# A change to a kernel

A Trainium2 kernel in raw Bass. Each change is traced through the code before it is run; then its result is given, and at the end why.

## The kernel

This version passes the check below. Parts that the changes do not touch are left out, as marked.

~~~python
from contextlib import ExitStack
import numpy as np
import concourse.bass as bass
from concourse import mybir
ALU = mybir.AluOpType
ACT = mybir.ActivationFunctionType
F32 = mybir.dt.float32
F32R = mybir.dt.float32r
I32 = mybir.dt.int32
AX_X = mybir.AxisListType.X
P = 128
# ... lines 12 to 18 stand in the diff
TYPES = 3
FFNS = NS + 2
UF = F // 2
UT = UF // P
UNITS = FFNS * F // UF
TPF = F // P
SLOTS = FFNS * TPF
LAG = 2
NU = 4
TT = T // P
# ... lines 29 to 35 stand in the diff
    0.5: ["mod_hidden"], 1.5: ["soma"], 2.5: ["mod", "gate_hidden"], 3.5: ["gate_logits"], 4.5: ["wgate"],
    24.5: ["tgate"], 27.5: ["out"], 31.5: ["turn"],
}
PLAN_SCALAR = {
    1: ["mod_hidden"], 2: ["soma"], 3: ["mod"], 4: ["gate_exp"], 5: ["wgate"],
    23.5: ["temp_hi"], 25: ["tgate"], 26: ["sg_hi"], 29: ["ln_sqrt"], 32: ["turn"], 33.5: ["x2_hi"],
# ... lines 42 to 56 left out
def from_slot(plan, first, head):
    return {**head, **{k: names for k, names in plan.items() if k >= first}}
FIRST_PLANS = {
    "sync": from_slot(PLAN_SYNC, 8, {5: ["mod"], 6: ["modb0", "modb1"]}),
    "tensor": from_slot(PLAN_TENSOR, 8, {2.5: ["mod_hidden"], 3.5: ["soma"], 4.5: ["mod"], 5.5: ["wgate"]}),
    "scalar": from_slot(PLAN_SCALAR, 8, {0.5: ["x_hi"], 1.5: ["ctx_hi"], 3: ["mod_hidden"], 4: ["soma"], 5: ["mod"],
                                         6: ["wgate"]}),
    "vector": from_slot(PLAN_VECTOR, 7.5, {0.5: ["ctx_scan", "x_lo"], 2: ["ctx_lo"], 3.5: ["mod_hidden_lo"],
# ... lines 65 to 72 stand in the diff
AUX_BANKS = {"mod_hidden": (0,), "mod": (1,), "gate_hidden": (0,), "gate_logits": (0,)}
GATING = {"gate_hidden", "gate_logits", "gate_exp", "gate_part", "gate_spread", "gate_max", "gate_soft",
          "mix0", "mix1", "mix2", "mix3", "store"}
def later(count):
# ... lines 77 to 90 left out
def build(nc, x, w_ctx, params, types_row, types_all, shared_wi, shared_wo, expert_wi, expert_wo,
          gate_w1, out):
    mod_scratch = nc.dram_tensor("mod_scratch", [D, T], F32, kind="Internal").ap()
    with ExitStack() as ctx:
        def sb(name, shape, dt=F32):
            return ctx.enter_context(nc.sbuf_tensor(name, shape, dt))
        def sem(name):
            return ctx.enter_context(nc.semaphore(name))
        def sems(name, n):
            return [sem(f"{name}{i}") for i in range(n)]
# ... lines 101 to 108 left out
        wc_hi = sb("wc_hi", [P, W_ALL], F32R)
        wc_lo = sb("wc_lo", [P, W_ALL], F32R)
# ... lines 111 to 116 left out
        x2 = sb("x2", [P, 2, CT, T])
        x2_hi = sb("x2_hi", [P, 2, CT, T], F32R)
        x2_lo = sb("x2_lo", [P, 2, CT, T], F32R)
        xt = sb("xt", [P, CT, T])
# ... lines 121 to 124 left out
        ctxt = sb("ctxt", [P, CT, T])
        temporal = sb("temporal", [P, CT, T])
        soma = sb("soma", [P, CT, T])
        gates = sb("gates", [P, CT, T])
        trace = sb("trace", [P, CT, T])
        modh = sb("modh", [P, T])
        modh_hi = sb("modh_hi", [P, T], F32R)
        modh_lo = sb("modh_lo", [P, T], F32R)
        mod = sb("mod", [D, T])
        modb = sb("modb", [P, 2, 2, T])
        normed = sb("normed", [P, TT, E])
        ident = sb("ident", [P, P])
        ones = sb("ones", [P, P])
# ... lines 138 to 152 left out
        g = sb("g", [P, 4])
        stats = sb("stats", [P, TT, 6])
        meanvar = sb("meanvar", [P, TT, 2])
        std = sb("std", [P, TT])
# ... lines 157 to 175 stand in the diff
        wo_hi_ready = sem("wo_hi_ready")
        wi_ready = sem("wi_ready")
        wo_ready = sem("wo_ready")
        up_done = sem("up_done")
# ... lines 180 to 184 left out
        aux_ready = sems("aux_ready", 2)
        aux_free = sems("aux_free", 2)
# ... lines 187 to 196 left out
        mod_ready = sem("mod_ready")
        mod_stored = sem("mod_stored")
        modb_loaded = sems("modb_loaded", 2)
# ... lines 200 to 216 left out
        x2_ready = sem("x2_ready")
# ... lines 218 to 228 left out
        open_hidden = sem("open_hidden")
        open_modh = sem("open_modh")
        open_mod = sem("open_mod")
        open_modded = sem("open_modded")
# ... lines 233 to 238 stand in the diff
        open_in_dve = sem("open_in_dve")
        open_trace = sem("open_trace")
        open_sum = sem("open_sum")
        open_temp_hi = sem("open_temp_hi")
        open_temp_split = sem("open_temp_split")
        open_tgate = sem("open_tgate")
        open_tsig = sem("open_tsig")
# ... lines 246 to 249 left out
        open_stats = sem("open_stats")
        open_meanvar = sem("open_meanvar")
        open_std = sem("open_std")
# ... lines 253 to 259 stand in the diff
        def y_at(i, parity):
            return 4 if i == 1 and parity else i
# ... lines 262 to 269 stand in the diff
            return par[:, c + i:c + i + 1]
        def drive(eng, mixture, beside):
            ctx_uses, gating_uses = (6, 6), (2, 0)
# ... lines 273 to 277 left out
            def run(b, parity, p, last):
# ... lines 279 to 305 left out
        def _(sp):
            expert = {}
            def load_wi(b, u):
                b, u, count, buf = unit_of(b, u)
                if later(count - 1):
                    sp.wait_ge(wi_ready, count - 1)
                sp.dma_start(raw_wi[:, buf, :], source(shared_wi, expert_wi, b, u)).then_inc(wi_loaded[buf], 16)
            def load_wo(b, u):
                b, u, count, buf = unit_of(b, u)
                if later(count - 1):
                    sp.wait_ge(wo_ready, count - 1)
                sp.dma_start(raw_wo[:, buf, :], source(shared_wo, expert_wo, b, u)).then_inc(wo_loaded[buf], 16)
            def source(shared, experts, b, u):
                ffn, half = u // 2, u % 2
                if ffn < NS:
                    return shared[ffn, half]
                if (ffn, half) == (NS, 0) and shared is shared_wi:
                    at = b if isinstance(b, int) else bass.ds(b, 1)
# ... lines 324 to 327 left out
            def load_x(m):
                if later(m * 2):
                    sp.wait_ge(x2_ready, m * 2)
                row = x[m] if isinstance(m, int) else x[bass.ds(m, 1)].rearrange("o p f -> (o p) f")
                sp.dma_start(xt[:, :, :].rearrange("p c t -> p (c t)"), row).then_inc(x_loaded, 16)
# ... lines 333 to 338 left out
            def beside(step, k, p):
# ... lines 340 to 342 left out
                elif step == "mod":
                    sp.wait_ge(mod_ready, n + 1)
                    sp.dma_start(mod_scratch, mod[:, :]).then_inc(mod_stored, 16)
                elif step.startswith("modb"):
                    q = int(step[-1])
                    if q == 0:
                        sp.wait_ge(mod_stored, n * 16 + 16)
                    if q >= 2:
                        sp.wait_ge(ema_in, (n - 1) * (2 * D) + 4 * (q - 1))
                    sp.dma_start(modb[:, q % 2, :, :], mod_scratch[2 * q:2 * q + 2, :].partition_broadcast(P))\
                        .then_inc(modb_loaded[q % 2], 16)
                elif step == "store":
                    sp.wait_ge(mixed, f * 8 + 8)
                    row = out[f] if isinstance(f, int) else out[bass.ds(f, 1)].rearrange("o p f -> (o p) f")
# ... lines 357 to 364 stand in the diff
            load_wi(0, 0)
            load_wo(0, 0)
            load_wi(0, 1)
# ... lines 368 to 376 stand in the diff
            sp.wait_ge(open_sum, D * CT)
            sp.dma_start(gw1[:, :, :].rearrange("p k e -> p (k e)"), gate_w1).then_inc(gw1_loaded, 16)
            sp.wait_ge(types_loaded, 32)
# ... lines 380 to 384 left out
            sp.wait_ge(out_stored, B * 16)
        @block.tensor
        def _(pe):
            def product(ps, w_hi, w_lo, x_hi, x_lo, start, stop):
                pe.matmul(ps, w_hi, x_hi, start=start, stop=False)
                pe.matmul(ps, w_hi, x_lo, start=False, stop=False)
                return pe.matmul(ps, w_lo, x_hi, start=False, stop=stop)
            def up(b, k, parity):
# ... lines 393 to 397 left out
                ps = ps_up[k % NU][:, :]
                for c in range(CT):
                    at = slice(c * UF + j * P, c * UF + (j + 1) * P)
# ... lines 401 to 403 left out
            def down(b, k):
# ... lines 405 to 409 left out
                for c in range(CT):
                    at = slice(j * E + c * P, j * E + (c + 1) * P)
# ... lines 412 to 415 left out
                    mm = product(ps_down[c][:, :], wo_hi[:, u % 2, at], wo_lo[:, u % 2, at], hid_hi[:, k % NU, :],
                                 hid_lo[:, k % NU, :], k % TPF == 0, k % TPF == TPF - 1)
                mm.then_inc(down_done, 1)
            def mixture(b, k, parity, last):
                if k + LAG < SLOTS:
                    up(b, k + LAG, parity)
# ... lines 422 to 428 stand in the diff
                    for i, (w, xh, xl) in enumerate(terms):
                        at = slice(w + m * P, w + (m + 1) * P)
                        mm = product(ps_aux[m][:, :], wc_hi[:, at], wc_lo[:, at], xh, xl, i == 0, i == len(terms) - 1)
                    mm.then_inc(aux_ready[m], 1)
            def beside(step, k, p):
                n, f = p.n, p.f
# ... lines 435 to 441 stand in the diff
                        pe.wait_ge(aux_free[0], p.aux[0]["mod_hidden"])
                    for c in range(CT):
                        at = slice(W_N1 + c * P, W_N1 + (c + 1) * P)
                        mm = product(ps_aux[0][:, :], wc_hi[:, at], wc_lo[:, at], xg_hi[:, c, :], xg_lo[:, c, :],
                                     c == 0, c == CT - 1)
                    mm.then_inc(aux_ready[0], 1)
                elif step == "mod":
# ... lines 449 to 463 stand in the diff
                        bank = t // 2
                        if t % 2 == 0:
                            if later(p.aux[bank]["out"]):
                                pe.wait_ge(aux_free[bank], p.aux[bank]["out"])
                        for c in range(CT):
                            tok = slice(t * P, (t + 1) * P)
                            at = slice(W_OUT + c * E, W_OUT + (c + 1) * E)
                            mm = product(ps_aux[bank][:, (t % 2) * E:(t % 2 + 1) * E], xg_hi[:, c, tok],
                                         xg_lo[:, c, tok], wc_hi[:, at], wc_lo[:, at], c == 0, c == CT - 1)
                        if t % 2 == 1:
                            mm.then_inc(aux_ready[bank], 1)
                elif step == "turn":
                    pe.wait_ge(normed_ready, n)
                    for c in range(CT):
# ... lines 478 to 481 left out
                        mm.then_inc(aux_ready[c], 1)
                elif step == "gate_hidden":
# ... lines 484 to 489 left out
                    mm.then_inc(aux_ready[0], 1)
                elif step == "gate_logits":
# ... lines 492 to 497 left out
                    mm.then_inc(aux_ready[0], 1)
            def context(ps, w, xh, xl, start, stop, m=0):
                at = slice(w + m * P, w + (m + 1) * P)
                return product(ps, wc_hi[:, at], wc_lo[:, at], xh, xl, start, stop)
            def fill(place):
                for _ in range(FILLERS[place]):
                    pe.matmul(ps_aux[1][:, 0:P], ones[:, :], ones[:, :], start=True, stop=True)
            def opening():
                pe.wait_ge(consts_ready, 1)
                fill("x")
                pe.wait_ge(wc_ready[0], 1)
                pe.wait_ge(x_ready, 1)
# ... lines 510 to 534 stand in the diff
                        pe.wait_ge(open_diag, at + 1)
                        pe.wait_ge(open_trace, at + 1)
                        pe.matmul(ps_down[c][:, :], diag[:, at * P:(at + 1) * P],
                                  open_traces[d % len(open_traces)][:, c, :], start=(d == 0), stop=(d == D - 1))\
                            .then_inc(open_sum, 1)
                for m in range(CT):
                    for c in range(CT):
                        pe.wait_ge(open_temp_split, c + 1)
# ... lines 543 to 548 stand in the diff
                        for c in range(CT):
                            tok = slice((2 * h + t) * P, (2 * h + t + 1) * P)
                            at = slice(W_OUT + c * E, W_OUT + (c + 1) * E)
                            mm = product(ps_up[h][:, t * E:(t + 1) * E], xg_hi[:, c, tok], xg_lo[:, c, tok],
                                         wc_hi[:, at], wc_lo[:, at], c == 0, c == CT - 1)
                    mm.then_inc(open_out, 1)
                pe.wait_ge(ident_loaded, 16)
                for h in range(2):
# ... lines 557 to 562 left out
                    mm.then_inc(open_turn, 1)
# ... lines 564 to 571 left out
        def _(act):
            def hi(out_ap, in_ap):
                return act.activation(out_ap, in_ap, ACT.Copy)
            def both(t):
                return t[:, :, :].rearrange("p c t -> p (c t)")
            def wi_round(b, u):
                b, u, count, buf = unit_of(b, u)
                act.wait_ge(wi_loaded[buf], b * (UNITS // 2 * 16) + 16 * (u // 2 + 1))
                if later(count * UT - UT):
                    act.wait_ge(up_done, count * UT - UT)
                hi(wi_hi[:, buf, :], raw_wi[:, buf, :]).then_inc(wi_hi_ready, 1)
            def wo_round(b, u):
# ... lines 584 to 587 left out
                hi(wo_hi[:, buf, :], raw_wo[:, buf, :]).then_inc(wo_hi_ready, 1)
            def relu(b, k):
# ... lines 590 to 592 left out
                act.activation(hid_hi[:, k % NU, :], ps_up[k % NU][:, :], ACT.Relu).then_inc(hid_hi_ready, 1)
            def read_out(b, ffn, parity):
# ... lines 595 to 599 left out
                for c in range(CT):
                    scale = wa_now[:, 0:1] if ffn == NS else 1.0
# ... lines 602 to 615 left out
            def beside(step, k, p):
                n, f = p.n, p.f
                if step in ("x_hi", "next_x_hi"):
                    m = n + (step == "next_x_hi")
                    act.wait_ge(x_loaded, m * 16 + 16)
                    hi(both(xg_hi), both(xt)).then_inc(x_hi_ready, 1)
                elif step in ("ctx_hi", "next_ctx_hi"):
                    m = n + (step == "next_ctx_hi")
                    act.wait_ge(ctx_ready, m * 2 + 2)
                    hi(both(ct_hi), both(ctxt)).then_inc(ctx_hi_ready, 1)
                elif step == "soma":
                    for c in range(CT):
                        act.wait_ge(aux_ready[c], p.aux[c]["soma"] + 1)
                        act.activation(soma[:, c, :], ps_aux[c][:, :], ACT.Gelu, bias=col(C_BSOMA, c))\
                            .then_inc(aux_free[c], 1)
                elif step == "mod_hidden":
                    act.wait_ge(aux_ready[0], p.aux[0]["mod_hidden"] + 1)
                    act.activation(modh[:, :], ps_aux[0][:, :], ACT.Gelu, bias=col(C_BN1)).then_inc(aux_free[0], 1)
                    act.wait_ge(aux_free[0], p.aux[0]["mod_hidden"] + 1)
                    hi(modh_hi[:, :], modh[:, :]).then_inc(modh_hi_ready, 1)
                elif step == "mod":
                    act.wait_ge(aux_ready[1], p.aux[1]["mod"] + 1)
                    act.activation(mod[:, :], ps_aux[1][0:D, :], ACT.Sigmoid, bias=par[0:D, C_BN2:C_BN2 + 1])\
                        .then_inc(aux_free[1], 1)
                    act.wait_ge(aux_free[1], p.aux[1]["mod"] + 1)
                    act.nop().then_inc(mod_ready, 1)
                elif step in ("wgate", "tgate"):
                    bias = {"wgate": C_BG, "tgate": C_BTEMP}[step]
                    for c in range(CT):
                        act.wait_ge(aux_ready[c], p.aux[c][step] + 1)
                        act.activation(gates[:, c, :], ps_aux[c][:, :], ACT.Sigmoid, bias=col(bias, c))\
                            .then_inc(aux_free[c], 1)
                elif step == "temp_hi":
                    act.wait_ge(ema_sum, (n - 1) * (2 * D) + 2 * D)
                    hi(both(ct_hi), both(temporal)).then_inc(temp_hi_ready, 1)
                elif step == "sg_hi":
                    act.wait_ge(sg_ready, (n - 1) * 2 + 2)
                    hi(both(xg_hi), both(gates)).then_inc(sg_hi_ready, 1)
                elif step == "ln_sqrt":
                    act.wait_ge(meanvar_ready, n)
                    act.activation(std[:, :], meanvar[:, :, 1], ACT.Sqrt, bias=eps[:, :]).then_inc(std_ready, 1)
                elif step == "turn":
                    if later((n - 1) * 16):
                        act.wait_ge(out_stored, (n - 1) * 16)
                    for c in range(CT):
                        act.wait_ge(aux_ready[c], p.aux[c]["turn"] + 1)
                        act.activation(x2[:, p.n_parity, c, :], ps_aux[c][:, :], ACT.Identity, bias=col(C_BETA, c),
                                       scale=col(C_GAMMA, c)).then_inc(aux_free[c], 1)
                elif step == "x2_hi":
                    act.wait_ge(x2_ready, n * 2 + 2)
                    hi(both(x2_hi[:, p.n_parity, :, :]), both(x2[:, p.n_parity, :, :])).then_inc(x2_hi_ready, 1)
                elif step == "gate_exp":
                    act.wait_ge(aux_ready[0], p.aux[0]["gate_logits"] + 1)
                    act.wait_ge(gate_max, f + 1)
                    act.activation(gsig[:, :], ps_aux[0][:, 0:4], ACT.Sigmoid, bias=gmax[:, :]).then_inc(aux_free[0], 1)
            def fetch_table(function):
                act.activation(warmth[:, :], eps[:, :], function).then_inc(warm, 1)
            def opening():
                act.wait_ge(par_loaded, 16)
                act.activation(alpha[:, :], par[:, C_TAU:C_TAU + D + 1], ACT.Exp).then_inc(alpha_exp, 1)
                act.wait_ge(consts_ready, 1)
                for c in range(CT):
                    act.activation(blend_w[:, c, :], par[:, C_BLEND + c * D:C_BLEND + (c + 1) * D], ACT.Exp,
                                   bias=soft[:, c:c + 1], accum_out=soft[:, 2 + c:3 + c]).then_inc(alpha_exp, 1)
                for t in range(TYPES):
                    act.activation(pairs[:, t, :], par[:, C_GV + t * NE:C_GV + (t + 1) * NE], ACT.Exp,
                                   bias=soft[:, 4 + t:5 + t], scale=10.0, accum_out=soft[:, 7 + t:8 + t])\
# ... lines 683 to 695 stand in the diff
                hi(modh_hi[:, :], modh[:, :]).then_inc(modh_hi_ready, 1)
                act.wait_ge(warm, 1)
                fetch_table(ACT.Sigmoid)
                act.wait_ge(open_mod, 1)
                act.activation(mod[:, :], ps_up[1][0:D, :], ACT.Sigmoid, bias=par[0:D, C_BN2:C_BN2 + 1])\
# ... lines 701 to 707 stand in the diff
                act.wait_ge(blend_ready, CT)
                act.wait_ge(ident_loaded, 16)
                for d in range(D):
                    for c in range(CT):
                        at = d * CT + c
                        act.activation(diag[:, at * P:(at + 1) * P], ident[:, :], ACT.Copy, scale=blend_w[:, c, d:d + 1])\
                            .then_inc(open_diag, 1)
                for c in range(CT):
                    act.wait_ge(open_soma, c + 1)
# ... lines 717 to 727 stand in the diff
                        act.activation(gates[:, c, half(h)], ps_aux[c][:, half(h)], ACT.Sigmoid, bias=col(C_BTEMP, c))\
                            .then_inc(open_tsig, 1)
                    for h in range(2):
                        act.wait_ge(open_sg, 2 * c + h + 1)
# ... lines 732 to 743 stand in the diff
                for h in range(2):
# ... lines 745 to 753 stand in the diff
            relu(0, 1)
            for _ in drive("scalar", mixture, beside):
                pass
        @block.vector
        def _(dve):
            def lo(out_ap, in_ap, hi_ap):
                return dve.tensor_tensor(out_ap, in_ap, f32(hi_ap), ALU.subtract)
            def both(t):
                return t[:, :, :].rearrange("p c t -> p (c t)")
            def relu_lo(b, k):
                dve.wait_ge(hid_hi_ready, b * SLOTS + (k + 1))
                dve.scalar_tensor_tensor(hid_lo[:, k % NU, :], ps_up[k % NU][:, :], 0.0, f32(hid_hi[:, k % NU, :]),
                                         ALU.max, ALU.subtract).then_inc(hid_ready, 1)
            def add_expert_b(b):
                dve.wait_ge(down_done, b * SLOTS + SLOTS)
                dve.wait_ge(y_ready, b * 8 + 8)
                for c in range(CT):
                    dve.scalar_tensor_tensor(y[:, 0, c, :], ps_down[c][:, :], wa_now[:, 1:2], y[:, 0, c, :],
                                             ALU.mult, ALU.add).then_inc(experts_ready, 1)
# ... lines 773 to 777 left out
            def shared_gate_part(b, parity):
                dve.wait_ge(y_ready, b * 8 + 6)
                for i, q in enumerate((2, 3, 4, 5, 6, 7)):
                    first = y[:, y_at(q // 2, parity), q % 2, 0:1]
                    if i == 0:
                        last = dve.tensor_scalar(gpart[:, :], gw1[:, q, :], first, None, ALU.mult)
                    else:
                        dve.wait_ge(gate_part, b * 8 + i)
                        last = dve.scalar_tensor_tensor(gpart[:, :], gw1[:, q, :], first, gpart[:, :], ALU.mult, ALU.add)
                    last.then_inc(gate_part, 1)
# ... lines 788 to 798 left out
            def mix(f, parity, i):
                at = MIX_ORDER.index(i)
                if at == 0:
                    dve.wait_ge(gate_soft, f * 6 + 6)
                for c in range(CT):
                    if at:
                        dve.wait_ge(mixed, f * 8 + (2 * at - 1 + c))
                    dve.scalar_tensor_tensor(x2[:, parity, c, :], y[:, y_at(i, parity), c, :], g[:, i:i + 1], x2[:, parity, c, :],
                                             ALU.mult, ALU.add).then_inc(mixed, 1)
            def beside(step, k, p):
                n, f = p.n, p.f
                if step in ("x_lo", "next_x_lo"):
                    m = n + (step == "next_x_lo")
                    dve.wait_ge(x_hi_ready, m + 1)
                    lo(both(xg_lo), both(xt), both(xg_hi)).then_inc(x_ready, 1)
                elif step in ("ctx_scan", "next_ctx_scan"):
                    m = n + (step == "next_ctx_scan")
                    dve.wait_ge(x_loaded, m * 16 + 16)
                    for c in range(CT):
                        dve.tensor_tensor_scan(ctxt[:, c, :], alpha[:, D:D + 1].broadcast_to([P, T]), xt[:, c, :], 0.0,
                                               ALU.mult, ALU.add).then_inc(ctx_ready, 1)
                elif step in ("ctx_lo", "next_ctx_lo"):
                    m = n + (step == "next_ctx_lo")
                    dve.wait_ge(ctx_hi_ready, m + 1)
                    lo(both(ct_lo), both(ctxt), both(ct_hi)).then_inc(ctx_split, 1)
                elif step == "mod_hidden_lo":
                    dve.wait_ge(modh_hi_ready, n + 1)
                    lo(modh_lo[:, :], modh[:, :], modh_hi[:, :]).then_inc(modh_split, 1)
                elif step == "gated":
                    for c in range(CT):
                        dve.wait_ge(aux_free[c], p.aux[c]["wgate"] + 1)
# ... lines 830 to 844 left out
                elif step.startswith("ema_out"):
# ... lines 846 to 849 left out
                    for c in range(CT):
                        dve.wait_ge(ema_trace, (n - 1) * (2 * D) + (2 * d + 1 + c))
                        if d == 0:
                            last = dve.tensor_scalar(temporal[:, c, :], trace[:, c, :], blend_w[:, c, 0:1], None, ALU.mult)
                        else:
                            last = dve.scalar_tensor_tensor(temporal[:, c, :], trace[:, c, :], blend_w[:, c, d:d + 1],
# ... lines 856 to 867 left out
                elif step == "ln_stats":
# ... lines 869 to 873 left out
                    for t in range(TT):
                        last = dve.bn_aggr(meanvar[:, t, :], stats[:, t, :])
                    last.then_inc(meanvar_ready, 1)
                elif step == "ln_norm":
# ... lines 878 to 880 left out
                    for t in range(TT):
                        last = dve.tensor_scalar(normed[:, t, :], ps_aux[t // 2][:, (t % 2) * E:(t % 2 + 1) * E],
# ... lines 883 to 896 left out
                elif step == "gate_part":
                    dve.wait_ge(experts_ready, f * 2 + 2)
                    for i, q in ((6, 0), (7, 1)):
                        dve.wait_ge(gate_part, f * 8 + i)
                        dve.scalar_tensor_tensor(gpart[:, :], gw1[:, q, :], y[:, 0, q, 0:1], gpart[:, :], ALU.mult,
                                                 ALU.add).then_inc(gate_part, 1)
                elif step == "gate_spread":
                    dve.wait_ge(aux_ready[0], p.aux[0]["gate_hidden"] + 1)
                    for c in range(CT):
                        last = dve.tensor_scalar(gspread[:, c, :], ones[:, :], ps_aux[0][:, c:c + 1], 0.0, ALU.mult, ALU.max)
                        last.then_inc(gate_spread, 1)
                    dve.wait_ge(gate_spread, f * 2 + 2)
                    dve.nop().then_inc(aux_free[0], 1)
                elif step == "gate_max":
                    dve.wait_ge(aux_ready[0], p.aux[0]["gate_logits"] + 1)
                    dve.tensor_reduce(gmax[:, :], ps_aux[0][:, 0:4], AX_X, ALU.max, negate=True).then_inc(gate_max, 1)
                elif step == "gate_soft":
                    dve.wait_ge(aux_free[0], p.aux[0]["gate_logits"] + 1)
                    dve.tensor_scalar(gexp[:, :], gsig[:, :], -1.0, 1.0, ALU.mult, ALU.add).then_inc(gate_soft, 1)
# ... lines 916 to 918 left out
                    dve.tensor_tensor(gexp[:, :], gexp[:, :], gsig[:, :], ALU.mult).then_inc(gate_soft, 1)
                    dve.wait_ge(gate_soft, f * 6 + 3)
                    dve.tensor_reduce(gsum[:, :], gexp[:, :], AX_X, ALU.add).then_inc(gate_soft, 1)
# ... lines 922 to 924 left out
                    dve.tensor_scalar(g[:, :], gexp[:, :], grec[:, :], None, ALU.mult).then_inc(gate_soft, 1)
# ... lines 926 to 950 left out
            def blend_weights():
                dve.wait_ge(alpha_exp, 1 + CT)
                step(dve.reciprocal(soft[:, 13:15], soft[:, 2:4]))
                sync()
                for c in range(CT):
                    dve.tensor_scalar(blend_w[:, c, :], blend_w[:, c, :], soft[:, 13 + c:14 + c], None, ALU.mult)\
                        .then_inc(blend_ready, 1)
            def expert_weights():
# ... lines 959 to 969 left out
                for t in range(TYPES):
                    for s in range(2):
                        if t == 0:
                            step(dve.tensor_scalar(wab[:, s, :], picks[:, t, :], pairs_s[:, s:s + 1], None, ALU.mult))
                        else:
                            step(dve.scalar_tensor_tensor(wab[:, s, :], picks[:, t, :], pairs_s[:, 2 * t + s:2 * t + s + 1],
                                                          wab[:, s, :], ALU.mult, ALU.add))
                    sync()
# ... lines 978 to 987 stand in the diff
                buf = open_traces[d % len(open_traces)]
                for c in range(CT):
                    if of_pool:
                        dve.wait_ge(open_in_pool, before * CT + c + 1)
                    else:
                        dve.wait_ge(open_in_dve, before * CT + c + 1)
                    dve.tensor_tensor_scan(buf[:, c, :], alpha[:, d:d + 1].broadcast_to([P, T]), buf[:, c, :], 0.0,
                                           ALU.mult, ALU.add).then_inc(open_trace, 1)
            def open_norm_in(h):
                dve.wait_ge(open_out, h + 1)
                for t in range(2):
                    dve.bn_stats(stats[:, 2 * h + t, :], ps_up[h][:, t * E:(t + 1) * E]).then_inc(open_stats, 1)
                for t in range(2):
                    dve.wait_ge(open_stats, 2 * h + t + 1)
                    last = dve.bn_aggr(meanvar[:, 2 * h + t, :], stats[:, 2 * h + t, :])
                last.then_inc(open_meanvar, 1)
            def open_norm_out(h):
# ... lines 1005 to 1008 left out
                for t in range(2):
                    at = 2 * h + t
                    last = dve.tensor_scalar(normed[:, at, :], ps_up[h][:, t * E:(t + 1) * E], meanvar[:, at, 0:1],
# ... lines 1012 to 1020 stand in the diff
            def opening():
                maxima_and_decays()
                dve.wait_ge(x_loaded, 16)
                for c in range(CT):
                    dve.tensor_tensor_scan(ctxt[:, c, :], alpha[:, D:D + 1].broadcast_to([P, T]), xt[:, c, :], 0.0,
                                           ALU.mult, ALU.add).then_inc(ctx_ready, 1)
# ... lines 1027 to 1039 stand in the diff
                    dve.tensor_tensor(gates[:, c, :], gates[:, c, :], xt[:, c, :], ALU.mult).then_inc(gated_ready, 1)
                dve.wait_ge(gated_ready, CT)
                for d in range(D):
                    for e, place in OPEN_VECTOR_INPUTS.items():
# ... lines 1044 to 1046 left out
                for c in range(CT):
                    dve.wait_ge(open_temp_hi, c + 1)
                    lo(ct_lo[:, c, :], ps_down[c][:, :], ct_hi[:, c, :]).then_inc(open_temp_split, 1)
                for c in range(CT):
                    for h in range(2):
                        dve.wait_ge(open_tsig, 2 * c + h + 1)
                        dve.tensor_tensor(gates[:, c, half(h)], gates[:, c, half(h)], soma[:, c, half(h)], ALU.mult)\
                            .then_inc(open_sg, 1)
                    for h in range(2):
                        dve.wait_ge(open_sg_hi, 2 * c + h + 1)
                        lo(xg_lo[:, c, half(h)], gates[:, c, half(h)], xg_hi[:, c, half(h)]).then_inc(open_sg_split, 1)
# ... lines 1058 to 1075 left out
        def _(pool):
            def wi_rest(b, u):
                b, u, count, buf = unit_of(b, u)
                pool.wait_ge(wi_hi_ready, count + 1)
                pool.tensor_tensor(wi_lo[:, buf, :], raw_wi[:, buf, :], f32(wi_hi[:, buf, :]), ALU.subtract)\
                    .then_inc(wi_ready, 1)
# ... lines 1082 to 1086 left out
            def mixture(b, k, parity, last):
# ... lines 1088 to 1090 left out
                if k % 4 == 2 and not (last and m + 2 >= UNITS):
                    wi_rest(b, m + 2)
            def open_input(d):
                if d >= len(open_traces):
                    pool.wait_ge(open_sum, (d - len(open_traces) + 1) * CT)
                pool.wait_ge(open_modb[d // 2], 16)
                for c in range(CT):
# ... lines 1098 to 1111 stand in the diff
            for _ in drive("gpsimd", mixture, None):
                pass
def kernel(**inputs):
    import concourse.bacc as bacc
    from concourse.bass_utils import run_bass_kernel_spmd
    a = {k: np.asarray(v) for k, v in inputs.items()}
    def rows(w):
        k, n = w.shape[0] // P, w.shape[1]
        return w.reshape(k, P, n).transpose(1, 0, 2).reshape(P, k * n)
    def cols(v):
        return v.reshape(-1, P).T
    def padded(w, r, c):
        out = np.zeros((r, c), np.float32)
        out[:w.shape[0], :w.shape[1]] = w
        return out
# ... lines 1127 to 1137 stand in the diff
    def wi_units(w):
        return w.reshape(-1, CT, P, 2, UF).transpose(0, 3, 2, 1, 4).reshape(-1, 2, P, CT * UF)
    def wo_units(w):
        return w.reshape(-1, 2, UT, P, E).transpose(0, 1, 3, 2, 4).reshape(-1, 2, P, UT * E)
    sent = {
        "x": np.concatenate([a["x"].reshape(B, T, CT, P).transpose(0, 3, 2, 1).reshape(B, P, CT * T),
                             np.zeros((1, P, CT * T), np.float32)]),
        "w_ctx": np.stack([w_ctx, padded(np.eye(P, dtype=np.float32), P, w_ctx.shape[1])]),
# ... lines 1146 to 1165 left out
~~~

## The check

Each version is built for the chip and then run in the instruction-level simulator with its race detector on. The run must end, and the outputs must be finite and agree with the reference within bounds. A version can fail by a data race, a semaphore race, a deadlock, NaN or inf, wrong values, a read of memory that it has not written, or a refusal by the build. The simulator fills memory that was never written with NaN and refuses most reads of bytes that still belong to an earlier tile. The race detector takes semaphore waits and drains, with what follows from them, as order. Queue order serves between TensorE's matmuls and transposes, except in the row-tile case below; on another engine it does not order a compute instruction's write after an earlier compute instruction's read, whatever the distance. It also counts as data races, when nothing orders them, two engines on one PSUM bank and 32-partition quadrant, reads included; two matmuls from different row tiles of one tiling mode into one bank and quadrant; and two Pool instructions in which different Q7 cores both read or both write the same 16 partitions, the cores being counted from each operand's start partition. A wait on an engine's compute instruction covers its earlier compute instructions. Most reads of SBUF or PSUM bytes last written under another tensor's name are refused, padding included.

## Change 1, to the kernel above

~~~diff
--- before.py
+++ after.py
@@ -12,7 +12,7 @@
 B, T, E = 8, 512, 256
 CT = E // P
 D = 8
-H1 = 64
+H1 = P // 2
 F = 1024
 NE = 4
 NS = 3
@@ -29,7 +29,7 @@
 LN_EPS = 1e-5
 W_N1, W_N2, W_GATE, W_SOMA, W_TEMP, W_OUT, W_ALL = np.cumsum(
     [0, CT * P, P, 2 * CT * E, CT * E, CT * E, CT * E]).tolist()
-W_PARTS = ((0, W_SOMA), (W_SOMA, W_ALL))
+W_PARTS = (slice(0, W_GATE), slice(W_GATE, W_SOMA), slice(W_SOMA, W_ALL))
 (C_BG, C_BSOMA, C_BTEMP, C_GAMMA, C_BETA, C_BN1, C_BN2, C_BLEND, C_TAU, C_GV, C_GW2, C_ALL) = np.cumsum(
     [0, CT, CT, CT, CT, CT, 1, 1, CT * D, D + 1, TYPES * NE, CT * 4]).tolist()
 PLAN_TENSOR = {
@@ -65,8 +65,9 @@
                                            7: ["gated"]}),
     "gpsimd": {},
 }
-FILLERS = {"x": 12, "traces": 14, "normed0": 6, "normed1": 8, "x2": 14}
-OPEN_VECTOR_INPUTS = {0: 0, 3: 2, 5: 4}
+FILLERS = {"x": 9, "out": 8, "normed0": 3, "normed1": 6, "x2": 12}
+OPEN_SPREAD = 2
+OPEN_VECTOR_INPUTS = {0: 0, 1: 1, 4: 3, 6: 5}
 GATE_PART_SLOT = 33
 MIX_ORDER = (1, 2, 3, 0)
 HALF = T // 2
@@ -157,19 +158,21 @@
         rstd = sb("rstd", [P, TT])
         eps = sb("eps", [P, 1])
         warmth = sb("warmth", [P, 1])
+        select = sb("select", [D, OPEN_SPREAD, P])
         ps_up = [ctx.enter_context(nc.psum_tensor(f"ps_up{i}", [P, T], F32)) for i in range(NU)]
         ps_down = [ctx.enter_context(nc.psum_tensor(f"ps_down{i}", [P, T], F32)) for i in range(CT)]
         ps_aux = [ctx.enter_context(nc.psum_tensor(f"ps_aux{i}", [P, T], F32)) for i in range(2)]
         par_loaded = sem("par_loaded")
         types_loaded = sem("types_loaded")
-        wc_loaded = sems("wc_loaded", 2)
+        wc_loaded = sems("wc_loaded", len(W_PARTS))
         ident_loaded = sem("ident_loaded")
         consts_ready = sem("consts_ready")
         consts_chain = sem("consts_chain")
         alpha_exp = sem("alpha_exp")
         blend_ready = sem("blend_ready")
         wc_hi_ready = sem("wc_hi_ready")
-        wc_ready = sems("wc_ready", 2)
+        wc_hi_last = sem("wc_hi_last")
+        wc_ready = sems("wc_ready", len(W_PARTS))
         wi_loaded = sems("wi_loaded", 2)
         wo_loaded = sems("wo_loaded", 2)
         wi_hi_ready = sem("wi_hi_ready")
@@ -233,6 +236,8 @@
         open_wgate = sem("open_wgate")
         open_wsig = sem("open_wsig")
         open_soma = sem("open_soma")
+        open_select = sem("open_select")
+        open_spread = sem("open_spread")
         open_modb = sems("open_modb", D // 2)
         open_diag = sem("open_diag")
         open_in_pool = sem("open_in_pool")
@@ -253,7 +258,7 @@
         open_rstd = sem("open_rstd")
         open_normed = sem("open_normed")
         open_turn = sem("open_turn")
-        open_turned = sem("open_turned")
+        open_base = sem("open_base")
         open_x2_hi = sem("open_x2_hi")
         def f32(ap):
             return ap.bitcast(F32)
@@ -262,8 +267,8 @@
         raw_wc = y[:, :, :, :].rearrange("p i c t -> p (i c t)")
         open_modulation = y[:, 1:5, :, :]
         diag = gw1[:, :, :].rearrange("p k e -> p (k e)")
-        open_traces = [trace[:, :, :], temporal[:, :, :], y[:, 0, :, :], x2[:, 0, :, :], x2[:, 1, :, :],
-                       ctxt[:, :, :]]
+        open_traces = [trace[:, :, :], temporal[:, :, :], x2[:, 0, :, :], x2[:, 1, :, :], ctxt[:, :, :],
+                       y[:, 0, :, :]]
         def half(h):
             return slice(h * HALF, (h + 1) * HALF)
         def col(c, i=0):
@@ -357,8 +362,8 @@
                     sp.dma_start(row, x2[:, p.f_parity, :, :].rearrange("p c t -> p (c t)")).then_inc(out_stored, 16)
             sp.dma_start(par[:, :], params).then_inc(par_loaded, 16)
             load_x(0)
-            for i, (start, end) in enumerate(W_PARTS):
-                sp.dma_start(raw_wc[:, start:end], w_ctx[0][:, start:end]).then_inc(wc_loaded[i], 16)
+            for i, part in enumerate(W_PARTS):
+                sp.dma_start(raw_wc[:, part], w_ctx[0][:, part]).then_inc(wc_loaded[i], 16)
             sp.dma_start(ident[:, :], w_ctx[1][:, 0:P]).then_inc(ident_loaded, 16)
             sp.dma_start(types_sb[:, :], types_row).then_inc(types_loaded, 16)
             sp.dma_start(types_b[:, :], types_all).then_inc(types_loaded, 16)
@@ -368,9 +373,9 @@
             sp.wait_ge(mod_ready, 1)
             sp.dma_start(mod_scratch, mod[:, :]).then_inc(mod_stored, 16)
             sp.wait_ge(mod_stored, 16)
-            for i in range(2):
+            for i in range(len(W_PARTS)):
                 sp.wait_ge(wc_ready[i], 1)
-            for q in range(D // 2):
+            for q in range(OPEN_SPREAD // 2, D // 2):
                 sp.dma_start(open_modulation[:, q, :, :], mod_scratch[2 * q:2 * q + 2, :].partition_broadcast(P))\
                     .then_inc(open_modb[q], 16)
             load_wo(0, 1)
@@ -422,7 +427,11 @@
                 elif not last:
                     up(b + 1, k + LAG - SLOTS, 1 - parity)
                 down(b, k)
-            def project(p, stage, first, terms):
+            def modulation(ps):
+                at = slice(W_N2, W_N2 + P)
+                pe.matmul(ps, wc_hi[:, at], modh_hi[:, :], start=True, stop=False)
+                return pe.matmul(ps, wc_hi[0:H1, at], modh_lo[0:H1, :], start=False, stop=True)
+            def project(p, stage, terms):
                 for m in range(CT):
                     if later(p.aux[m][stage]):
                         pe.wait_ge(aux_free[m], p.aux[m][stage])
@@ -435,7 +444,7 @@
                 x_terms = lambda w: [(w + c * E, xg_hi[:, c, :], xg_lo[:, c, :]) for c in range(CT)]
                 c_terms = lambda w: [(w + c * E, ct_hi[:, c, :], ct_lo[:, c, :]) for c in range(CT)]
                 if step == "soma":
-                    project(p, "soma", 0, x_terms(W_SOMA))
+                    project(p, "soma", x_terms(W_SOMA))
                 elif step == "mod_hidden":
                     pe.wait_ge(x_ready, n + 1)
                     if later(p.aux[0]["mod_hidden"]):
@@ -449,15 +458,13 @@
                     pe.wait_ge(modh_split, n + 1)
                     if later(p.aux[1]["mod"]):
                         pe.wait_ge(aux_free[1], p.aux[1]["mod"])
-                    at = slice(W_N2, W_N2 + P)
-                    product(ps_aux[1][:, :], wc_hi[:, at], wc_lo[:, at], modh_hi[:, :], modh_lo[:, :], True, True)\
-                        .then_inc(aux_ready[1], 1)
+                    modulation(ps_aux[1][:, :]).then_inc(aux_ready[1], 1)
                 elif step == "wgate":
                     pe.wait_ge(ctx_split, n + 1)
-                    project(p, "wgate", 0, x_terms(W_GATE) + c_terms(W_GATE + CT * E))
+                    project(p, "wgate", x_terms(W_GATE) + c_terms(W_GATE + CT * E))
                 elif step == "tgate":
                     pe.wait_ge(temp_split, n)
-                    project(p, "tgate", 0, c_terms(W_TEMP))
+                    project(p, "tgate", c_terms(W_TEMP))
                 elif step == "out":
                     pe.wait_ge(sg_split, n)
                     for t in range(TT):
@@ -510,25 +517,28 @@
                 for c in range(CT):
                     mm = context(ps_up[0][:, :], W_N1 + c * P, xg_hi[:, c, :], xg_lo[:, c, :], c == 0, c == CT - 1)
                 mm.then_inc(open_hidden, 1)
+                pe.wait_ge(wc_ready[1], 1)
                 for m in range(CT):
                     for c in range(CT):
                         context(ps_aux[m][:, :], W_GATE + c * E, xg_hi[:, c, :], xg_lo[:, c, :], c == 0, False, m)
                 pe.wait_ge(modh_split, 1)
-                context(ps_up[1][:, :], W_N2, modh_hi[:, :], modh_lo[:, :], True, True).then_inc(open_mod, 1)
+                modulation(ps_up[1][:, :]).then_inc(open_mod, 1)
                 pe.wait_ge(ctx_split, 1)
                 for m in range(CT):
                     for c in range(CT):
                         mm = context(ps_aux[m][:, :], W_GATE + (CT + c) * E, ct_hi[:, c, :], ct_lo[:, c, :], False,
                                      c == CT - 1, m)
                     mm.then_inc(open_wgate, 1)
-                pe.wait_ge(wc_ready[1], 1)
+                pe.wait_ge(open_select, OPEN_SPREAD)
+                pe.wait_ge(mod_ready, 1)
+                for d in range(OPEN_SPREAD):
+                    pe.matmul(ps_up[d][:, :], select[:, d, :], mod[:, :], start=True, stop=True).then_inc(open_spread, 1)
+                pe.wait_ge(wc_ready[2], 1)
                 for m in range(CT):
                     for c in range(CT):
                         mm = context(ps_up[2 + m][:, :], W_SOMA + c * E, xg_hi[:, c, :], xg_lo[:, c, :], c == 0,
                                      c == CT - 1, m)
                     mm.then_inc(open_soma, 1)
-                pe.wait_ge(open_wsig, CT)
-                fill("traces")
                 for d in range(D):
                     for c in range(CT):
                         at = d * CT + c
@@ -543,6 +553,8 @@
                         mm = context(ps_aux[m][:, :], W_TEMP + c * E, ct_hi[:, c, :], ct_lo[:, c, :], c == 0,
                                      c == CT - 1, m)
                     mm.then_inc(open_tgate, 1)
+                pe.wait_ge(open_tsig, 2 * CT)
+                fill("out")
                 for h in range(2):
                     pe.wait_ge(open_sg_split, 3 + h)
                     for t in range(2):
@@ -683,13 +695,12 @@
                         .then_inc(alpha_exp, 1)
                 act.wait_ge(x_loaded, 16)
                 hi(both(xg_hi), both(xt)).then_inc(x_hi_ready, 1)
-                act.wait_ge(wc_loaded[0], 16)
-                hi(wc_hi[:, slice(*W_PARTS[0])], raw_wc[:, slice(*W_PARTS[0])]).then_inc(wc_hi_ready, 1)
+                for i in range(2):
+                    act.wait_ge(wc_loaded[i], 16)
+                    hi(wc_hi[:, W_PARTS[i]], raw_wc[:, W_PARTS[i]]).then_inc(wc_hi_ready, 1)
+                fetch_table(ACT.Gelu)
                 act.wait_ge(ctx_ready, CT)
                 hi(both(ct_hi), both(ctxt)).then_inc(ctx_hi_ready, 1)
-                act.wait_ge(wc_loaded[1], 16)
-                hi(wc_hi[:, slice(*W_PARTS[1])], raw_wc[:, slice(*W_PARTS[1])]).then_inc(wc_hi_ready, 1)
-                fetch_table(ACT.Gelu)
                 act.wait_ge(open_hidden, 1)
                 act.activation(modh[:, :], ps_up[0][:, :], ACT.Gelu, bias=col(C_BN1)).then_inc(open_modh, 1)
                 act.wait_ge(open_modh, 1)
@@ -701,7 +712,6 @@
                     .then_inc(open_modded, 1)
                 act.wait_ge(open_modded, 1)
                 act.activation(mod[:, :], mod[:, :], ACT.Copy, bias=0.5).then_inc(mod_ready, 1)
-                wi_round(0, 0)
                 for c in range(CT):
                     act.wait_ge(open_wgate, c + 1)
                     act.activation(gates[:, c, :], ps_aux[c][:, :], ACT.Sigmoid, bias=col(C_BG, c)).then_inc(open_wsig, 1)
@@ -717,11 +727,14 @@
                     act.activation(soma[:, c, :], ps_up[2 + c][:, :], ACT.Gelu, bias=col(C_BSOMA, c))
                 act.wait_ge(warm, 2)
                 fetch_table(ACT.Sigmoid)
+                wi_round(0, 0)
                 wo_round(0, 0)
                 wi_round(0, 1)
                 for c in range(CT):
                     act.wait_ge(open_sum, (D - 1) * CT + c + 1)
                     hi(ct_hi[:, c, :], ps_down[c][:, :]).then_inc(open_temp_hi, 1)
+                for c in range(CT):
+                    act.activation(x2[:, 0, c, :], xt[:, c, :], ACT.Identity, bias=col(C_BETA, c)).then_inc(open_base, 1)
                 for c in range(CT):
                     act.wait_ge(open_tgate, c + 1)
                     for h in range(2):
@@ -732,12 +745,6 @@
                         hi(xg_hi[:, c, half(h)], gates[:, c, half(h)]).then_inc(open_sg_hi, 1)
                 act.wait_ge(warm, 3)
                 fetch_table(ACT.Sqrt)
-                def scale_shift(h):
-                    act.wait_ge(open_turn, h + 1)
-                    for c in range(CT):
-                        last = act.activation(x2[:, 0, c, half(h)], ps_up[2 + h][:, c * HALF:(c + 1) * HALF],
-                                              ACT.Identity, bias=col(C_BETA, c), scale=col(C_GAMMA, c))
-                    last.then_inc(open_turned, 1)
                 def x2_round(h):
                     act.wait_ge(x2_ready, h + 1)
                     hi(x2_hi[:, 0, :, half(h)], x2[:, 0, :, half(h)]).then_inc(open_x2_hi, 1)
@@ -745,9 +752,7 @@
                     act.wait_ge(open_meanvar, h + 1)
                     act.activation(std[:, 2 * h:2 * h + 2], meanvar[:, 2 * h:2 * h + 2, 1], ACT.Sqrt, bias=eps[:, :])\
                         .then_inc(open_std, 1)
-                scale_shift(0)
                 x2_round(0)
-                scale_shift(1)
                 x2_round(1)
             opening()
             relu(0, 0)
@@ -978,10 +983,15 @@
             def open_input(d):
                 if d >= len(open_traces):
                     dve.wait_ge(open_sum, (d - len(open_traces) + 1) * CT)
-                dve.wait_ge(open_modb[d // 2], 16)
-                for c in range(CT):
-                    dve.tensor_tensor(open_traces[d % len(open_traces)][:, c, :], open_modulation[:, d // 2, d % 2, :],
-                                      gates[:, c, :], ALU.mult).then_inc(open_in_dve, 1)
+                if d < OPEN_SPREAD:
+                    dve.wait_ge(open_spread, d + 1)
+                    modulation = ps_up[d][:, :]
+                else:
+                    dve.wait_ge(open_modb[d // 2], 16)
+                    modulation = open_modulation[:, d // 2, d % 2, :]
+                for c in range(CT):
+                    dve.tensor_tensor(open_traces[d % len(open_traces)][:, c, :], modulation, gates[:, c, :], ALU.mult)\
+                        .then_inc(open_in_dve, 1)
             def open_scan(d):
                 of_pool = d not in OPEN_VECTOR_INPUTS
                 before = sum((e in OPEN_VECTOR_INPUTS) != of_pool for e in range(d))
@@ -1012,9 +1022,12 @@
                                              rstd[:, at:at + 1], ALU.subtract, ALU.mult)
                 last.then_inc(open_normed, 1)
             def open_residual(h):
-                dve.wait_ge(open_turned, h + 1)
-                dve.tensor_tensor(x2[:, 0, :, half(h)], x2[:, 0, :, half(h)], xt[:, :, half(h)], ALU.add)\
-                    .then_inc(x2_ready, 1)
+                dve.wait_ge(open_base, CT)
+                dve.wait_ge(open_turn, h + 1)
+                for c in range(CT):
+                    last = dve.scalar_tensor_tensor(x2[:, 0, c, half(h)], ps_up[2 + h][:, c * HALF:(c + 1) * HALF],
+                                                    col(C_GAMMA, c), x2[:, 0, c, half(h)], ALU.mult, ALU.add)
+                last.then_inc(x2_ready, 1)
             def open_x2_lo(h):
                 dve.wait_ge(open_x2_hi, h + 1)
                 return lo(x2_lo[:, 0, :, half(h)], x2[:, 0, :, half(h)], x2_hi[:, 0, :, half(h)])
@@ -1027,13 +1040,22 @@
                 dve.wait_ge(x_hi_ready, 1)
                 lo(both(xg_lo), both(xt), both(xg_hi)).then_inc(x_ready, 1)
                 dve.wait_ge(wc_hi_ready, 1)
-                lo(wc_lo[:, slice(*W_PARTS[0])], raw_wc[:, slice(*W_PARTS[0])], wc_hi[:, slice(*W_PARTS[0])])\
-                    .then_inc(wc_ready[0], 1)
+                lo(wc_lo[:, 0:W_N2], raw_wc[:, 0:W_N2], wc_hi[:, 0:W_N2])
+                at = slice(W_N2, W_N2 + P)
+                lo(wc_hi[H1:P, at], raw_wc[H1:P, at], wc_hi[H1:P, at]).then_inc(wc_ready[0], 1)
+                dve.wait_ge(wc_hi_ready, 2)
+                lo(wc_lo[:, W_PARTS[1]], raw_wc[:, W_PARTS[1]], wc_hi[:, W_PARTS[1]]).then_inc(wc_ready[1], 1)
+                dve.wait_ge(wc_loaded[2], 16)
+                dve.tensor_copy(wc_hi[:, W_PARTS[2]], raw_wc[:, W_PARTS[2]]).then_inc(wc_hi_last, 1)
                 dve.wait_ge(ctx_hi_ready, 1)
                 lo(both(ct_lo), both(ctxt), both(ct_hi)).then_inc(ctx_split, 1)
-                blend_weights()
+                dve.wait_ge(ident_loaded, 16)
+                for d in range(OPEN_SPREAD):
+                    dve.tensor_scalar(select[:, d, :], ones[0:D, :], ident[0:D, d:d + 1], None, ALU.mult)\
+                        .then_inc(open_select, 1)
                 dve.wait_ge(modh_hi_ready, 1)
                 lo(modh_lo[:, :], modh[:, :], modh_hi[:, :]).then_inc(modh_split, 1)
+                blend_weights()
                 expert_weights()
                 for c in range(CT):
                     dve.wait_ge(open_wsig, c + 1)
@@ -1098,14 +1120,14 @@
                     pool.tensor_tensor(open_traces[d % len(open_traces)][:, c, :], open_modulation[:, d // 2, d % 2, :],
                                        gates[:, c, :], ALU.mult).then_inc(open_in_pool, 1)
             def opening():
-                pool.wait_ge(wc_hi_ready, 2)
-                pool.tensor_tensor(wc_lo[:, slice(*W_PARTS[1])], raw_wc[:, slice(*W_PARTS[1])],
-                                   f32(wc_hi[:, slice(*W_PARTS[1])]), ALU.subtract).then_inc(wc_ready[1], 1)
-                wi_rest(0, 0)
+                pool.wait_ge(wc_hi_last, 1)
+                pool.tensor_tensor(wc_lo[:, W_PARTS[2]], raw_wc[:, W_PARTS[2]], f32(wc_hi[:, W_PARTS[2]]), ALU.subtract)\
+                    .then_inc(wc_ready[2], 1)
                 pool.wait_ge(gated_ready, CT)
                 for d in range(D):
                     if d not in OPEN_VECTOR_INPUTS:
                         open_input(d)
+                wi_rest(0, 0)
                 wo_rest(0, 0)
                 wi_rest(0, 1)
             opening()
@@ -1127,11 +1149,11 @@
     def every(v):
         return np.tile(v.reshape(1, -1), (P, 1))
     w_ctx = np.concatenate([
-        rows(padded(a["L0_cond_Wn1"].T, E, P)), padded(a["cond_256"].T, P, P), rows(a["L0_cond_Wg"].T),
+        rows(np.tile(a["L0_cond_Wn1"].T, (1, 2))), padded(np.tile(a["cond_256"].T, (2, 1)), P, P), rows(a["L0_cond_Wg"].T),
         rows(a["L0_cond_Wsoma"].T), rows(a["L0_cond_Wtemp"].T), rows(a["L0_cond_Wout"].T)], axis=1)
     params = np.concatenate([
         cols(a["L0_cond_bg"]), cols(a["L0_cond_bsoma"]), cols(a["L0_cond_btemp"]), cols(a["L0_cond_gamma"]),
-        cols(a["L0_cond_beta"]), padded(a["L0_cond_bn1"][:, None], P, 1), padded(a["condB_bn2"][:, None], P, 1),
+        cols(a["L0_cond_beta"]), np.tile(a["L0_cond_bn1"][:, None], (2, 1)), padded(a["condB_bn2"][:, None], P, 1),
         a["cond_1024"].reshape(D, CT, P).transpose(2, 1, 0).reshape(P, CT * D),
         every(np.concatenate([a["condB_tauraws"], a["L0_cond_tau_ctx"].reshape(1)])),
         every(a["L1_cond_gate_vecs"]), rows(a["L1_cond_gate_w2"])], axis=1)
~~~

### Trace

1. The hunks in order.
 - `H1 = P // 2` stays 64. `W_PARTS` becomes three slices: 0:384, 384:1408, 1408:2944.
 - Fillers: "traces" goes, "out" comes. `OPEN_SPREAD = 2`. Vector inputs become d = 0, 1, 4, 6 at places 0, 1, 3, 5.
 - New `select` [8, 2, 128], with new semaphores `wc_hi_last`, `open_select`, `open_spread`, `open_base`. `open_turned` goes.
 - `open_traces` is reordered: x2[0] and x2[1] at 2 and 3, ctxt at 4, y[0] at 5.
 - SP loads three weight parts and broadcasts only q = 1..3.
 - PE gets `modulation`, the select matmuls into `ps_up[0..1]`, a moved fill, and `project` loses an argument.
 - ACT rounds parts 0 and 1, delays `wi_round(0, 0)`, and writes xt + beta to x2[0] in place of `scale_shift`.
 - DVE takes the residual from PSUM, rewrites half of the W_N2 weights, and copies part 2. Pool delays `wi_rest(0, 0)`. The host tiles Wn1, cond_256 and bn1.

2. Is the folded modulation the same sum? Wn1.T is tiled to 128 columns and bn1 to 128 rows, so modh rows 64..127 repeat rows 0..63. cond_256.T is tiled to 128 rows. `lo(wc_hi[H1:P, at], raw_wc[H1:P, at], wc_hi[H1:P, at])` leaves hi weights in rows 0..63 and the remainder in rows 64..127. The first matmul gives w_hi·m_hi + w_lo·m_hi; the second, over `[0:H1]`, adds w_hi·m_lo. These are the three old products. Padded output columns have zero weights, and only `[0:D]` is read.

3. Is the in-place rewrite ordered? ACT wrote wc_hi part 0 and `dve.wait_ge(wc_hi_ready, 1)` covers it. The earlier lo touches columns 0:256 only, not 256:384. The output is F32R as in the other remainders, and both inputs start at partition 64, one quadrant. `wc_ready[0]` rides on the second instruction and so covers the first. Columns 256:384 of wc_lo are now unwritten; the only readers were the old `product` and `context` calls on W_N2, both replaced.

4. Do K = 128 and K = 64 matmuls accumulating into one bank race across row tiles? One spans all row groups and the other starts at row 0 with 64 rows; they are not two different row tiles of one tiling mode, and their row groups overlap. The Trainium skill (TensorE) states that matmuls start and end in program order. The select matmuls have K = 8 at row 0, each alone in its bank. This leaves a small doubt about how mixed tile sizes are judged, but no printed rule is broken.

5. Weight parts. PE waits `wc_ready[0]` for N1/N2, `wc_ready[1]` before W_GATE, `wc_ready[2]` before W_SOMA; W_TEMP and W_OUT come later. For part 2, DVE waits `wc_loaded[2]` and copies, then Pool waits `wc_hi_last` and subtracts. All three parts of wc_hi have a writer. SP waits all three `wc_ready` before overwriting y[:, 2..4], which overlap raw_wc columns 2048:2944.

6. The select path. Who writes `ones` before DVE reads it? The writer is in left-out lines; ACT waits `consts_ready` before the `x_hi_ready` increment, and DVE waits that, so order follows. ident is covered by `ident_loaded`. select[k, d, m] is 1 where k = d, so the matmul broadcasts mod[d]. Every byte of the [8, 2, 128] tile is written for d = 0 and 1. PE waits `open_select` 2 and `mod_ready` 1; `mod_ready` follows ACT's reads of ps_up[0] (modh) and ps_up[1] (mod), so both banks are free. DVE reads them after `open_spread` d+1 while soma goes to ps_up[2..3], other banks. The next writes there, "out", follow `open_sg_split`, a later DVE instruction.

7. Trace loops. DVE inputs run 0, 1, 4, 6; Pool 2, 3, 5, 7.
 - Scan counts: d = 0 waits dve 1, 2; d = 1 waits 3, 4; d = 4 waits 5, 6; d = 6 waits 7, 8. Pool d = 2, 3, 5, 7 wait 1, 2 up to 7, 8. All are met.
 - Input 6 reuses trace after `open_sum` 2; input 7 reuses temporal after `open_sum` 4.
 - `open_modb[0]` is never raised; the waits use index 1 (d = 2, 3), 2 (4, 5) and 3 (6, 7) only.
 - The lines between the place loop and the scan are left out.

8. Buffer hazards after the reordering. d = 4 writes ctxt on DVE: ACT's read is covered by `ctx_hi_ready`, and DVE's own earlier read by its `wait_ge(gated_ready, CT)`, a wait on a later DVE instruction. d = 5 writes y[0] on Pool: the raw_wc readers of columns 0:1024 are ACT (which DVE waited for) and DVE, both behind `gated_ready`.

9. Does the base write race with trace d = 2, which also uses x2[0]? ACT waited `open_sum` up to 16, covering every diag matmul, and each waited for its scan. DVE's residual waits `open_base` 2 and `open_turn` h+1, with one PSUM input, one SBUF input and a [P, 1] scalar, which is legal. The value is turn·gamma + (xt + beta), as before. `x2_ready` still rises once per half. `load_x(1)` waits 2 of it, which follows ACT's read of xt through `open_base`.

10. Removed waits. `pe.wait_ge(open_wsig, CT)` guarded ps_aux after the gate sigmoids. The next ps_aux writes, tgate, wait `open_temp_split`, which follows `open_temp_hi`, an ACT instruction after those sigmoids. The new fill writes ps_aux[1] after `open_tsig` 4, all reads done. `open_turned` has no printed user left.

11. Is there a waiting cycle? ACT's parts 0 and 1 need only DMAs. DVE's select and modh_lo need ident and ACT's modh, which needs PE's hidden product, which needs `wc_ready[0]` and `x_ready`, both earlier on DVE. `blend_weights` now follows `modh_split`; ACT waits `blend_ready` only after mod and the gate sigmoids. Pool's input 7 needs PE's d = 1, hence ACT's diag, issued before `wi_round(0, 0)`. `open_tsig` 4 needs only DVE multiplies and remainders, not "out". No cycle appears.

12. Space: select adds 1 KiB per partition. Unprinted shapes prevent a total, and the growth is small.

13. Forecast: no printed line yields a fault. The riskiest access is Pool and DVE rewriting y[0] and ctxt as trace buffers, closed by the `gated_ready` waits; next is the K = 64 accumulation, which program order on TensorE serves. A pass is expected, with remaining doubt on mixed row tile sizes and unseen lines.

Verdict before the run: it passes the check (chance of passing: 80 in 100).

### Result

The version passed the check.

## Why change 1 passed

A near version failed with a data race:

~~~text
RaceCondition: Single-core race (core 0)
WRITE(wc_hi) without proper synchronization with prior op READ(wc_hi) which is DVE instruction #11, but this WRITE is only synchronized with DVE instructions through #7.
Prior Instruction I-5046 : DVE TensorTensor wait:S[wc_hi_ready]>=1 out=[dt.float32r@wc_lo_set:[[2944, 128], [1, 384]]] in=[dt.float32@y_set:[[5120, 128], [1, 384]], dt.float32@wc_hi_set:[[2944, 128], [1, 384]]] op=AluOpType.subtract 
Current Instruction I-5047 : DVE TensorTensor out=[dt.float32r@wc_hi_set+188672:[[2944, 64], [1, 128]]] in=[dt.float32@y_set+327936:[[5120, 64], [1, 128]], dt.float32@wc_hi_set+188672:[[2944, 64], [1, 128]]] op=AluOpType.subtract  update:S[wc_ready0]++1
~~~

From that version to this one:

~~~diff
--- before.py
+++ after.py
@@ -1041,5 +1041,5 @@
                 lo(both(xg_lo), both(xt), both(xg_hi)).then_inc(x_ready, 1)
                 dve.wait_ge(wc_hi_ready, 1)
-                lo(wc_lo[:, W_PARTS[0]], raw_wc[:, W_PARTS[0]], wc_hi[:, W_PARTS[0]])
+                lo(wc_lo[:, 0:W_N2], raw_wc[:, 0:W_N2], wc_hi[:, 0:W_N2])
                 at = slice(W_N2, W_N2 + P)
                 lo(wc_hi[H1:P, at], raw_wc[H1:P, at], wc_hi[H1:P, at]).then_inc(wc_ready[0], 1)
~~~

The easiest break was the in-place rewrite on DVE. `lo(wc_hi[H1:P, at], raw_wc[H1:P, at], wc_hi[H1:P, at])` writes wc_hi partitions 64..127, columns 256:384, directly after another `lo` that reads wc_hi, with no wait between them.

The near version's first `lo` covered `W_PARTS[0]`, that is `slice(0, W_GATE)`, columns 0:384. It read the bytes that the next instruction overwrites. The message names exactly this pair: I-5046 reads 384 columns on 128 partitions; I-5047 writes 64 by 128 elements from offset 188672 = 64·2944 + 256. It says the write is synchronized only through DVE instruction #7, while the read is #11.

The rule is the check's: queue order on an engine other than TensorE does not order a compute instruction's write after an earlier compute instruction's read. Here the first `lo` stops at `0:W_N2`, column 256, so the two instructions share no wc_hi byte. ACT's write of these columns is covered by `dve.wait_ge(wc_hi_ready, 1)`.

The shorter range leaves wc_lo columns 256:384 unwritten. That is sound because `modulation` reads only wc_hi: folded rows 64..127 carry the remainder, and `wc_hi[0:H1, at]` takes modh_lo.

On a chip. No chip run of this version is shown, and a pass in the simulator leaves that open.

The trace in hindsight. The forecast was right. Step 3 decided it: "the earlier lo touches columns 0:256 only, not 256:384", together with the note that wc_lo's gap has no reader. Step 13 nevertheless ranked the trace buffers as the riskiest access; the near run points to step 3's pair.

Step 11 has two false phrases. "ACT's parts 0 and 1 need only DMAs": ACT first passes `act.wait_ge(consts_ready, 1)`. "`open_tsig` 4 needs only DVE multiplies and remainders": it also needs ACT's sigmoids and PE's `open_tgate` 2. Neither makes a cycle: `open_tgate` 2 comes before "out" on PE, and the writer of `consts_ready`, which is not printed, raised it in a run that ended.

The pass settles, for this check, step 4's doubt about the K = 128 and K = 64 matmuls in one bank. Steps 6 and 7 leaned on left-out lines: the writer of `ones`, and the place loop.

To carry over. When a DVE instruction is changed to overwrite part of its own input buffer in place, check that no earlier DVE instruction, whatever the distance, reads those bytes, or that a wait that covers it or an explicit drain stands between; then check that nothing reads what a narrowed write no longer fills.
